# Reordered TensorE work and a split, reversed last group in `finish_attention`

A Trainium2 kernel in raw Bass, reviewed for correctness before it was run.

## The reference

~~~python
import numpy as np
import jax
import jax.numpy as jnp
def _softmax(x, axis=-1):
    return jax.nn.softmax(x, axis=axis)
def _gelu(x):
    return jax.nn.gelu(x, approximate=True)
def _silu(x):
    return jax.nn.silu(x)
def _sigmoid(x):
    return jax.nn.sigmoid(x)
def _layernorm(x, axis=-1, eps=1e-05):
    m = jnp.mean(x, axis=axis, keepdims=True)
    v = jnp.var(x, axis=axis, keepdims=True)
    return (x - m) / jnp.sqrt(v + eps)
def _scatter_add(tgt, idx, src, axis=0):
    return tgt.at[idx].add(src)
def _segment_sum(src, seg, n):
    return jax.ops.segment_sum(src, seg, n)
kernel_name = 'mk_gnn_preln_d2_gnn_r8_91cdb6'
def setup_inputs(seed: int=0):
    np.random.seed(seed)
    _w = jnp.asarray
    def _rec_inputs():
        import jax
        import jax.numpy as jnp
        _gk = jax.random.key(seed)
        x = -0.000202 + 1 * jax.random.normal(jax.random.fold_in(_gk, 1), (6250, 128), jnp.float32)
        _s = jax.random.randint(jax.random.fold_in(_gk, 2), (100000,), 0, 6250, jnp.int32)
        _d = jax.random.randint(jax.random.fold_in(_gk, 3), (100000,), 0, 6250, jnp.int32)
        _loop = jnp.arange(6250, dtype=jnp.int32)
        src = jnp.concatenate([_s, _d, _loop])
        dst = jnp.concatenate([_d, _s, _loop])
        _o = jnp.argsort(dst, stable=True)
        src = src[_o]
        dst = dst[_o]
        edge_attr_50 = jax.random.uniform(jax.random.fold_in(_gk, 11), (206250, 50), jnp.float32, 0.0, 1)
        edge_type_3 = jax.random.randint(jax.random.fold_in(_gk, 13), (206250,), 0, 3, jnp.int32)
        node_type_3 = jax.random.randint(jax.random.fold_in(_gk, 14), (6250,), 0, 3, jnp.int32)
        return (x, src, dst, edge_attr_50, edge_type_3, node_type_3)
    x, src, dst, edge_attr_50, edge_type_3, node_type_3 = _rec_inputs()
    def _L0_gnn_setup():
        import jax, jax.numpy as jnp
        import numpy as np
        N = 6250
        E = 100000
        IN_C = 128
        OUT_C = 128
        N_TYPES = 3
        NEG_SLOPE = 0.2
        key = jax.random.key(seed)
        ks = jax.random.split(key, 10)
        x = jax.random.normal(ks[0], (N, IN_C), dtype=jnp.float32)
        edge_index = jax.random.randint(ks[1], (2, E), 0, N, dtype=jnp.int32)
        edge_type = jax.random.randint(ks[2], (E,), 0, N_TYPES, dtype=jnp.int32)
        node_type = jax.random.randint(ks[3], (N,), 0, 3, dtype=jnp.int32)
        s = 1.0 / np.sqrt(IN_C)
        emb_table = jax.random.normal(ks[4], (3, IN_C), dtype=jnp.float32)
        W = jax.random.normal(ks[5], (N_TYPES, IN_C, OUT_C), dtype=jnp.float32) * s
        att_src = jax.random.normal(ks[6], (N_TYPES, OUT_C), dtype=jnp.float32) * s
        att_dst = jax.random.normal(ks[7], (N_TYPES, OUT_C), dtype=jnp.float32) * s
        bias = jax.random.normal(ks[8], (N_TYPES, OUT_C), dtype=jnp.float32) * 0.01
        return {'x': x, 'edge_index': edge_index, 'edge_type': edge_type, 'node_type': node_type, 'emb_table': emb_table, 'W': W, 'att_src': att_src, 'att_dst': att_dst, 'bias': bias}
    _L0_gnn_all = _L0_gnn_setup()
    _L0_gnn_in = {k: v for k, v in _L0_gnn_all.items() if k in ('emb_table', 'W', 'att_src', 'att_dst', 'bias')}
    del _L0_gnn_all
    def _L1_gnn_setup():
        import jax, jax.numpy as jnp
        import numpy as np
        N_NODES = 6250
        N_EDGES = 200000
        HIDDEN = 128
        N_RBF = 50
        def _linear_init(key, fan_in, fan_out):
            kw, kb = jax.random.split(key)
            bound = 1.0 / np.sqrt(fan_in)
            W = jax.random.uniform(kw, (fan_in, fan_out), minval=-bound, maxval=bound, dtype=jnp.float32)
            b = jax.random.uniform(kb, (fan_out,), minval=-bound, maxval=bound, dtype=jnp.float32)
            return (W, b)
        key = jax.random.key(seed)
        ks = jax.random.split(key, 9)
        x = jax.random.normal(ks[0], (N_NODES, HIDDEN), dtype=jnp.float32)
        edge_index = jax.random.randint(ks[1], (2, N_EDGES), 0, N_NODES, dtype=jnp.int32)
        edge_attr = jax.random.uniform(ks[2], (N_EDGES, N_RBF), dtype=jnp.float32)
        fW1, fb1 = _linear_init(ks[3], N_RBF, HIDDEN)
        fW2, fb2 = _linear_init(ks[4], HIDDEN, HIDDEN)
        dW, db = _linear_init(ks[5], HIDDEN, HIDDEN)
        uW1, ub1 = _linear_init(ks[6], HIDDEN, HIDDEN)
        uW2, ub2 = _linear_init(ks[7], HIDDEN, HIDDEN)
        return {'x': x, 'edge_index': edge_index, 'edge_attr': edge_attr, 'fW1': fW1, 'fb1': fb1, 'fW2': fW2, 'fb2': fb2, 'dW': dW, 'db': db, 'uW1': uW1, 'ub1': ub1, 'uW2': uW2, 'ub2': ub2}
    _L1_gnn_all = _L1_gnn_setup()
    _L1_gnn_in = {k: v for k, v in _L1_gnn_all.items() if k in ('fW1', 'fb1', 'fW2', 'fb2', 'dW', 'db', 'uW1', 'ub1', 'uW2', 'ub2')}
    del _L1_gnn_all
    return {'x': x, 'src': src, 'dst': dst, 'edge_attr_50': edge_attr_50, 'edge_type_3': edge_type_3, 'node_type_3': node_type_3, 'L0_gnn_emb_table': _L0_gnn_in['emb_table'], 'L0_gnn_W': _L0_gnn_in['W'], 'L0_gnn_att_src': _L0_gnn_in['att_src'], 'L0_gnn_att_dst': _L0_gnn_in['att_dst'], 'L0_gnn_bias': _L0_gnn_in['bias'], 'L1_gnn_fW1': _L1_gnn_in['fW1'], 'L1_gnn_fb1': _L1_gnn_in['fb1'], 'L1_gnn_fW2': _L1_gnn_in['fW2'], 'L1_gnn_fb2': _L1_gnn_in['fb2'], 'L1_gnn_dW': _L1_gnn_in['dW'], 'L1_gnn_db': _L1_gnn_in['db'], 'L1_gnn_uW1': _L1_gnn_in['uW1'], 'L1_gnn_ub1': _L1_gnn_in['ub1'], 'L1_gnn_uW2': _L1_gnn_in['uW2'], 'L1_gnn_ub2': _L1_gnn_in['ub2']}
def reference(x, src, dst, edge_attr_50, edge_type_3, node_type_3, L0_gnn_emb_table, L0_gnn_W, L0_gnn_att_src, L0_gnn_att_dst, L0_gnn_bias, L1_gnn_fW1, L1_gnn_fb1, L1_gnn_fW2, L1_gnn_fb2, L1_gnn_dW, L1_gnn_db, L1_gnn_uW1, L1_gnn_ub1, L1_gnn_uW2, L1_gnn_ub2):
    import jax
    import jax.numpy as jnp
    def _L0_gnn_ref(x, edge_index, edge_type, node_type, emb_table, W, att_src, att_dst, bias):
        import jax, jax.numpy as jnp
        import numpy as np
        N = 6250
        E = 100000
        IN_C = 128
        OUT_C = 128
        N_TYPES = 3
        NEG_SLOPE = 0.2
        n = x.shape[0]
        x = x + emb_table[node_type]
        src, dst = (edge_index[0], edge_index[1])
        out_sum = jnp.zeros((n, OUT_C), dtype=x.dtype)
        for t in range(N_TYPES):
            xw = x @ W[t]
            a_s = xw @ att_src[t]
            a_d = xw @ att_dst[t]
            mask = edge_type == t
            e_raw = jax.nn.leaky_relu(a_s[src] + a_d[dst], NEG_SLOPE)
            e_self = jax.nn.leaky_relu(a_s + a_d, NEG_SLOPE)
            e_masked = jnp.where(mask, e_raw, -jnp.inf)
            m = jnp.maximum(jax.ops.segment_max(e_masked, dst, num_segments=n), e_self)
            m = jax.lax.stop_gradient(m)
            w_edge = jnp.where(mask, jnp.exp(e_raw - m[dst]), 0.0)
            w_self = jnp.exp(e_self - m)
            denom = jax.ops.segment_sum(w_edge, dst, num_segments=n) + w_self
            num = jax.ops.segment_sum(w_edge[:, None] * xw[src], dst, num_segments=n) + w_self[:, None] * xw
            out_sum = out_sum + num / denom[:, None] + bias[t]
        return out_sum
    def _L1_gnn_ref(x, edge_index, edge_attr, fW1, fb1, fW2, fb2, dW, db, uW1, ub1, uW2, ub2):
        import jax, jax.numpy as jnp
        import numpy as np
        N_NODES = 6250
        N_EDGES = 200000
        HIDDEN = 128
        N_RBF = 50
        def _linear_init(key, fan_in, fan_out):
            kw, kb = jax.random.split(key)
            bound = 1.0 / np.sqrt(fan_in)
            W = jax.random.uniform(kw, (fan_in, fan_out), minval=-bound, maxval=bound, dtype=jnp.float32)
            b = jax.random.uniform(kb, (fan_out,), minval=-bound, maxval=bound, dtype=jnp.float32)
            return (W, b)
        src, dst = (edge_index[0], edge_index[1])
        filters = jax.nn.silu(edge_attr @ fW1 + fb1) @ fW2 + fb2
        messages = (x[src] @ dW + db) * filters
        aggregated = jax.ops.segment_sum(messages, dst, num_segments=x.shape[0])
        upd = jax.nn.silu(aggregated @ uW1 + ub1) @ uW2 + ub2
        return x + upd
    edge_index = jnp.stack([src, dst])
    h = jnp.maximum(_layernorm(x, axis=-1), 0.0)
    x = x + _L0_gnn_ref(h, edge_index, edge_type_3, node_type_3, L0_gnn_emb_table, L0_gnn_W, L0_gnn_att_src, L0_gnn_att_dst, L0_gnn_bias)
    h = jnp.maximum(_layernorm(x, axis=-1), 0.0)
    x = x + _L1_gnn_ref(h, edge_index, edge_attr_50, L1_gnn_fW1, L1_gnn_fb1, L1_gnn_fW2, L1_gnn_fb2, L1_gnn_dW, L1_gnn_db, L1_gnn_uW1, L1_gnn_ub1, L1_gnn_uW2, L1_gnn_ub2)
    return x
_drawn_inputs = setup_inputs
def setup_inputs(seed=0):
    import zlib
    import numpy as np
    out = dict(_drawn_inputs(seed))
    spreads = {}
    factors = {'edge_attr_50': 5.857,
     'L0_gnn_bias': 5.754,
     'L1_gnn_db': 5.845,
     'L1_gnn_ub1': 8.0,
     'L1_gnn_ub2': 3.478}
    for name, (base, spread) in spreads.items():
        noise = np.random.default_rng([zlib.crc32(name.encode()), seed]).standard_normal(out[name].shape)
        drawn = base * np.exp(spread * noise) if base else spread * noise
        out[name] = jnp.asarray(drawn.astype(out[name].dtype))
    for name, factor in factors.items():
        out[name] = (out[name] * factor).astype(out[name].dtype)
    return out
~~~

## The kernel before

This version passed the check below.

Parts that the change does not touch are left out, as marked.

~~~python
import numpy as np
import concourse.bass as bass
from concourse import mybir
from contextlib import ExitStack
N, D, NT, RBF = 6250, 128, 3, 50
E = 206250
P = 128
CH = 6
UE = CH * P
SL = 6
NU = -(-E // (UE * SL)) * SL
TURNS = NU // SL
UNITS = -(-E // UE)
REST = UNITS - (TURNS - 1) * SL
REST_CH = -(-(E - (UNITS - 1) * UE) // P)
EP = NU * UE
W = 32
KEYS = NT * W
G = 7
TILES = -(-N // P)
GROUPS = TILES // G
GN = G * P
NP = TILES * P
NW = NP + W
PASSES = NP // W
ROW = D + 1 + NT
TQ = NU // 3
SLOPE = 0.2
EPS = 1e-5
STEP = 2.0 ** 50
# ... lines 31 to 33 left out
ALU, ACT, AX = mybir.AluOpType, mybir.ActivationFunctionType, mybir.AxisListType
# ... lines 35 to 37 left out
class Held:
    def __init__(self, nc, ctx):
        sb = lambda name, shape, dt=fp32: ctx.enter_context(nc.sbuf_tensor(name, shape, dt))
# ... lines 41 to 76 left out
def prepare(nc, h, a, acc, state, typ, table, project):
    with ExitStack() as ctx:
        sb = lambda name, shape, dt=fp32: ctx.enter_context(nc.sbuf_tensor("pr_" + name, shape, dt))
        pb = lambda name, n=1024: ctx.enter_context(nc.psum_tensor("pr_" + name, [P, n], fp32))
        sem = lambda name: ctx.enter_context(nc.semaphore("pr_" + name))
# ... lines 82 to 221 left out
        def _(dve):
# ... lines 223 to 262 left out
            dve.wait_ge(dst_in, 16)
            nc.vector.tensor_reduce(out=lim[:, 0, :], in_=raw[:, :, :], op=ALU.min, axis=AX.X).then_inc(s_dst, 1)
            nc.vector.tensor_reduce(out=lim[:, 1, :], in_=raw[:, :, :], op=ALU.max, axis=AX.X).then_inc(s_lims, 1)
            nc.vector.tensor_copy(h.dst[:, :, :], raw[:, :, :]).then_inc(s_dst, 1)
            dve.wait_ge(s_weights, 1)
# ... lines 268 to 272 left out
            group(1, 1, 0, (0, 0, True))
            dve.wait_ge(s_turned, 1)
            for k, op in enumerate((ALU.min, ALU.max)):
                nc.vector.tensor_reduce(out=col[0:TQ, k, :], in_=ps_l[0:TQ, k * 512:k * 512 + 3 * P].rearrange("u (q p) -> u q p", q=3),
# ... lines 277 to 289 left out
            dve.wait_ge(s_steps, 2)
            nc.vector.tensor_reduce(out=top[:, :], in_=span[:, :], op=ALU.max, axis=AX.X).then_inc(s_steps, 1)
            dve.wait_ge(s_steps, 3)
            nc.vector.tensor_scalar(h.wide[:, :], top[:, :], W - 0.5, None, ALU.is_gt).then_inc(s_steps, 1)
            dve.wait_ge(s_steps, 4)
            nc.vector.tensor_scalar(h.narrow[:, :], h.wide[:, :], -1.0, 1.0, ALU.mult, ALU.add)
            nc.vector.tensor_scalar(h.passes[:, :], h.wide[:, :], PASSES - 1.0, 1.0, ALU.mult, ALU.add)
            turned(g, False)
STEPS = 8
def start_pass(nc, dve, h, r, steps, key_ready, begun, rel, typ=None, less_key=None):
    done = [0]
    def link(ins):
# ... lines 302 to 318 left out
    if less_key is not None:
        nc.vector.tensor_scalar(less_key, rel, -1.0, -STEP, ALU.add, ALU.mult).then_inc(key_ready, 1)
    else:
        nc.vector.tensor_scalar(h.key[:, :, :], rel, -1.0, None, ALU.add).then_inc(key_ready, 1)
    dve.wait_ge(key_ready, r + 1)
    dve.sem_inc(begun, 1)
# ... lines 325 to 344 left out
LOAD = 3
LOADS = SL // LOAD
def first_indices(sp, a, idx, idx_in):
    for v in range(LOADS):
        sp.dma_start(idx[v][:, :], a["src"][v, :, 0:P // 2, :]).then_inc(idx_in[v], 16)
def load_indices(sp, a, h, idx, idx_in, gathered, landed, also=lambda r, i, v: None):
    def read(r, i, v, count=SL):
        s = min(v * LOAD + LOAD, count) - 1
# ... lines 353 to 370 left out
    sp.sem_inc(landed, 1)
def gather_units(pool, h, table, xg, width, idx, idx_in, gathered, xg_free, pool_turn):
    with pool.Fori(0, pass_count(pool, h)) as r:
        def turn(i, first, count):
            for s in range(count):
                if s % LOAD == 0:
                    pool.wait_ge(idx_in[s // LOAD], 16 * (r * TURNS + i + 1))
                pool.wait_ge(xg_free, r * UNITS + (XS if first else i * SL + s + 1))
                pool.sem_inc(pool_turn, 1)
                for c in range(chunks_of(i, s)):
# ... lines 381 to 383 left out
XS = 6
assert XS == SL
def attention_edges(nc, h, a, acc, state, typ, table, project):
    with ExitStack() as ctx:
        sb = lambda name, shape, dt=fp32: ctx.enter_context(nc.sbuf_tensor("ae_" + name, shape, dt))
        pb = lambda name, n=512: ctx.enter_context(nc.psum_tensor("ae_" + name, [P, n], fp32))
        sem = lambda name: ctx.enter_context(nc.semaphore("ae_" + name))
# ... lines 391 to 408 left out
        HALF = CH // 2 * KEYS
# ... lines 410 to 424 left out
        def den_row(eng, t):
            eng.dma_start(project.den[0:TILES, t, :], state[64:65, t, 0:NP].rearrange("o (j p) -> o j p", p=P)).then_inc(den_out[t], 16)
        @block.sync
        def _(sp):
# ... lines 429 to 440 left out
        def _(act):
# ... lines 442 to 448 left out
            with act.Fori(0, pass_count(act, h)) as r:
# ... lines 450 to 471 left out
                def elsewhere(s, unit):
                    keys = less_key[:, bass.ds(unit, 1), :].rearrange("p o c -> p (o c)")
                    for c in range(CH):
                        nc.scalar.activation(off[:, s % 2, c, :], h.iota, ACT.Square, bias=keys[:, c:c + 1], scale=STEP)
                def turn(i, first, count):
                    for s in range(count):
                        n = r * UNITS + i * SL + s + 1
# ... lines 479 to 505 left out
        def _(pe):
# ... lines 507 to 517 left out
            with pe.Fori(0, pass_count(pe, h)) as r:
# ... lines 519 to 527 left out
                def back(n, fresh):
# ... lines 529 to 532 left out
                    nc.tensor.matmul(ps_a[64:65, KEYS:2 * KEYS], by_key[:, D:D + 1], h.ident[0:KEYS, 0:KEYS], start=True, stop=True).then_inc(s_back, 1)
                def turned(n):
                    pe.wait_ge(s_high, n)
                    nc.tensor.transpose(ps_tz[0:KEYS, 0:P], high[:, :], h.ident).then_inc(s_turned, 1)
                def targets(n, base, fresh):
                    if not fresh:
# ... lines 539 to 544 left out
                def maxima(n, s):
                    pe.wait_ge(s_rise, n)
                    nc.tensor.matmul(ps_m[s % 2][:, 0:2 * KEYS], h.less_row32[0:64, :], rise[:, :, :].rearrange("p a k -> p (a k)"),
                                     start=True, stop=True).then_inc(s_less, 1)
                def turn(i, first, count):
                    base = bases(nc, mybir.EngineType.PE, h, i * SL, count)
                    for s in range(count):
# ... lines 552 to 587 left out
        def _(dve):
            nc.vector.memset(rise[:, :, :], 0.0).then_inc(rise_zero, 1)
            with dve.Fori(0, pass_count(dve, h)) as r:
                def types(unit):
                    of = typ[:, bass.ds(unit, 1), :].rearrange("p o c -> p (o c)")
                    nc.vector.tensor_tensor(oh3[:, :, :], of.unsqueeze(2).to_broadcast([P, CH, NT]),
                                            h.iota[:, 0:NT].unsqueeze(1).to_broadcast([P, CH, NT]), ALU.is_equal).then_inc(s_oh, 1)
                def score(n, s, i):
                    dve.wait_ge(gathered[s], landed_by(r, i, s))
                    dve.wait_ge(s_oh, n)
                    nc.vector.tensor_tensor(pick[:, :, :], oh3[:, :, :], xg[:, s % XS, :, D + 1:ROW], ALU.mult).then_inc(s_pick, 1)
                    dve.wait_ge(s_pick, n)
                    nc.vector.tensor_reduce(out=sc[:, s % 2, :], in_=pick[:, :, :], op=ALU.add, axis=AX.X).then_inc(s_score, 1)
                def mask(n, s):
                    dve.wait_ge(s_raw, n)
                    nc.vector.scalar_tensor_tensor(out=scores, in0=off[:, s % 2, :, :].rearrange("p (h c) k -> p h (c k)", h=2), scalar=-1.0,
                                                   in1=scores, op0=ALU.mult, op1=ALU.add).then_inc(s_masked, 1)
                def leaky(n, s):
                    dve.wait_ge(s_upper, n)
                    nc.vector.scalar_tensor_tensor(out=by_half[s % 3], in0=scores, scalar=SLOPE, in1=upper[:, :].rearrange("p (h k) -> p h k", h=2),
                                                   op0=ALU.mult, op1=ALU.add).then_inc(s_leaky, 1)
                def highest(n, s):
                    dve.wait_ge(s_leaky, n)
                    nc.vector.tensor_reduce(out=high[:, :], in_=by_chunk[s % 3].rearrange("p c k -> p k c"), op=ALU.max, axis=AX.X).then_inc(s_high, 1)
                def highest_key(n):
                    dve.wait_ge(s_turned, n)
                    nc.vector.tensor_reduce(out=high_k[:, :], in_=ps_tz[0:KEYS, 0:P], op=ALU.max, axis=AX.X).then_inc(s_highk, 1)
                def raise_max(n, base):
                    m = state[32:33, :, bass.ds(base, W)]
                    new, fall = rise[32:33, 0, :], rise[32:33, 1, :]
                    dve.wait_ge(s_z, n)
                    nc.vector.tensor_tensor(kv(new), kv(ps_z[32:33, 0:KEYS]), m, ALU.max).then_inc(s_new, 1)
                    dve.wait_ge(s_new, n)
                    nc.vector.tensor_tensor(kv(fall), kv(new), m, ALU.subtract).then_inc(s_rise, 1)
                    dve.wait_ge(s_rise, n)
                    nc.vector.tensor_tensor(m, m, kv(new), ALU.max)
                def subtract(n, s):
                    dve.wait_ge(s_less, n)
                    nc.vector.tensor_tensor(by_chunk[s % 3], by_chunk[s % 3], less_max[s % 2].unsqueeze(1).to_broadcast([P, CH, KEYS]),
                                            ALU.add).then_inc(s_sub, 1)
                def scale(n, s, base, fresh, final):
                    win = bass.ds(base, W)
# ... lines 630 to 636 left out
                def add_sums(n, base, final):
# ... lines 638 to 641 left out
                    nc.vector.tensor_tensor(acc[:, :, win], acc[:, :, win], kv(ps_a[:, 0:KEYS]), ALU.add)
                    nc.vector.tensor_tensor(state[64:65, :, win], state[64:65, :, win], kv(ps_a[64:65, KEYS:2 * KEYS]), ALU.add).then_inc(s_den, 1)
                def step(n, s, i, unit, base, stages, fresh, late=0):
                    look, chain, weigh, rescaled, merge = (k in stages for k in range(5))
                    if weigh:
# ... lines 647 to 662 left out
                    if chain:
                        highest(n - 1, s - 1)
                def turn(i, first, count):
                    back = 0 if first else 4
                    base = bases(nc, mybir.EngineType.DVE, h, i * SL - back, count - 2 + back)
# ... lines 668 to 671 left out
                with dve.If(r < 1), dve.Fori(0, GROUPS) as g:
                    dve.wait_ge(row_out, NT * g + 2 * NT)
                    own = state[32:33, :, bass.ds(g * GN, GN)]
                    nc.vector.scalar_tensor_tensor(out=own, in0=own, scalar=SLOPE, in1=own, op0=ALU.mult, op1=ALU.max).then_inc(row_max, 1)
                turns(dve, turn)
                base = bases(nc, mybir.EngineType.DVE, h, UNITS - 4, 4)
# ... lines 678 to 682 left out
            for t in range(1, NT):
                nc.vector.tensor_tensor(project.bias[:, 0, :], project.bias[:, 0, :], project.bias[:, t, :], ALU.add).then_inc(project.summed, 1)
                dve.wait_ge(project.summed, t)
HALVES = ((0, 4), (4, G))
PAIRS = ((0, 1), (2, 3), (4, 5), (6,))
class Project:
    def __init__(self, nc, ctx):
        sb = lambda name, shape: ctx.enter_context(nc.sbuf_tensor("pj_" + name, shape, fp32))
        self.w, self.dw, self.bias = sb("w", [P, NT, D]), sb("dw", [P, D]), sb("bias", [P, NT, D])
        self.den = sb("den", [TILES, NT, P])
        self.loaded, self.summed, self.first_in, self.firsts, self.pairs = (
            ctx.enter_context(nc.semaphore("pj_" + k)) for k in "loaded summed first_in firsts pairs".split())
    def load(self, sp, a):
        sp.dma_start(self.w[:, :, :], a["L0_gnn_W"].rearrange("t i o -> i t o")).then_inc(self.loaded, 16)
        sp.dma_start(self.dw[:, :], a["L1_gnn_dW"][:, :]).then_inc(self.loaded, 16)
        sp.dma_start(self.bias[:, :, :], a["L0_gnn_bias"].rearrange("(o t) f -> o t f", o=1).to_broadcast([P, NT, D])).then_inc(self.loaded, 16)
    def part(self, j, t):
        k = j % G
        if t == 0:
# ... lines 702 to 709 left out
    def first(self, nc, acc, g, half):
        for k in range(*HALVES[half]):
            last = self.product(nc, acc, g * G + k, 0)
        last.then_inc(self.firsts, 1)
    def pair(self, nc, acc, n):
        g, q = divmod(n, len(PAIRS))
        for k in PAIRS[q]:
            for t in range(1, NT):
                last = self.product(nc, acc, g * G + k, t)
        last.then_inc(self.pairs, 1)
class Sources:
    def __init__(self, nc, ctx):
        self.idx = [ctx.enter_context(nc.sbuf_tensor(f"ce_idx{v}", [P, LOAD * CH], i32)) for v in range(LOADS)]
        self.idx_in = [ctx.enter_context(nc.semaphore(f"ce_idx_in{v}")) for v in range(LOADS)]
RUNS = ((0, 1), (2, 3), (4, 5, 6))
def part_counts():
    order = [(g * G + k, t) for g in range(GROUPS) for run in RUNS for t in range(1 if g else 0, NT) for k in run]
    return {part: n + 1 for n, part in enumerate(order)}
def finish_attention(nc, h, a, acc, table, y, project, sources):
    with ExitStack() as ctx:
        sb = lambda name, shape, dt=fp32: ctx.enter_context(nc.sbuf_tensor("fa_" + name, shape, dt))
        pb = lambda name: ctx.enter_context(nc.psum_tensor("fa_" + name, [P, 1024], fp32))
        sem = lambda name: ctx.enter_context(nc.semaphore("fa_" + name))
        r, db = sb("r", [P, NT, TILES]), sb("db", [P, D])
        x, relu, hd = sb("x", [P, GROUPS - 1, G, D]), sb("relu", [P, 2, G, D]), sb("hd", [P, 2, G, D])
        scaled = sb("scaled", [P, 2, G, D])
        stats, moments = sb("stats", [P, G, 6]), sb("moments", [P, G, 2])
        dev, inv, shift, eps = sb("dev", [P, G]), sb("inv", [P, G]), sb("shift", [P, G]), sb("eps", [P, 1])
        ht = sb("ht", [P, GN])
        ps_h, ps_m = pb("ps_h"), pb("ps_m")
        ps_den = ps_m[:, 0:NT * TILES].rearrange("p (t j) -> p t j", t=NT)
        x_in, stored = ([sem(f"{k}{s}") for s in range(n)] for k, n in (("x_in", GROUPS), ("stored", 2)))
        (s_den, s_inverted, db_in, epsilon, s_bias, s_xb, s_scaled, s_part, s_stats, s_var,
         s_dev, s_inv, s_shift, s_relu, s_y, s_turned, s_ht, s_hd, s_hdc) = (sem(k) for k in (
             "den inverted db_in eps bias xb scaled part stats var dev inv shift relu y turned ht hd hdc").split())
        parts = part_counts()
        block = ctx.enter_context(nc.Block())
        def rows(g):
            return x[:, g - 1, :, :] if g else h.first_x
        @block.sync
        def _(sp):
            def load_x(g):
                sp.dma_start(rows(g), a["x"][g, :, :, :]).then_inc(x_in[g], 16)
            def store(g):
                sp.wait_ge(s_hdc, g + 1)
                sp.dma_start(table[g * GN:(g + 1) * GN, :].rearrange("(t p) r -> p t r", p=P), hd[:, g % 2, :, :]).then_inc(stored[g % 2], 16)
            for g in range(1, 4):
                load_x(g)
            sp.dma_start(db[:, :], a["L1_gnn_db"].rearrange("(o f) -> o f", o=1).to_broadcast([P, D])).then_inc(db_in, 16)
            for g in range(4, GROUPS):
                load_x(g)
            first_indices(sp, a, sources.idx, sources.idx_in)
            for g in range(GROUPS):
                store(g)
            for s in range(2):
                sp.wait_ge(stored[s], 16 * ((GROUPS + 1 - s) // 2))
        @block.gpsimd
        def _(pool):
            def add_bias(g):
                if g:
                    pool.wait_ge(x_in[g], 16)
                else:
                    pool.wait_ge(project.first_in, 16)
                for a0, a1 in HALVES:
                    nc.gpsimd.tensor_tensor(rows(g)[:, a0:a1, :], rows(g)[:, a0:a1, :],
                                            project.bias[:, 0, :].unsqueeze(1).to_broadcast([P, a1 - a0, D]),
                                            ALU.add).then_inc(s_bias if g else s_xb, 1)
            def add_scaled(g):
                for k, (a0, a1) in enumerate(HALVES):
                    pool.wait_ge(s_bias, 2 * g - 1 + k)
                    pool.wait_ge(s_scaled, 2 * g - 1 + k)
                    nc.gpsimd.tensor_tensor(rows(g)[:, a0:a1, :], rows(g)[:, a0:a1, :], scaled[:, g % 2, a0:a1, :], ALU.add).then_inc(s_xb, 1)
            def add_relu(g):
                pool.wait_ge(s_relu, 2 * g + 2)
                nc.gpsimd.tensor_tensor(y[:, g, :, :], rows(g), relu[:, g % 2, :, :], ALU.add).then_inc(s_y, 1)
            pool.wait_ge(project.summed, NT - 1)
            for g in range(4):
                add_bias(g)
            add_scaled(1)
            for g in range(GROUPS - 1):
                if g + 2 < GROUPS:
                    add_scaled(g + 2)
                add_relu(g)
                if g + 4 < GROUPS:
                    add_bias(g + 4)
        @block.tensor
        def _(pe):
            def first(g, k):
                if g == 1:
                    pe.wait_ge(s_part, max(parts[j, 0] for j in range(*HALVES[k])))
                else:
                    pe.wait_ge(s_scaled, 2 * (g - 1) - 1 + k)
                project.first(nc, acc, g, k)
            def pair(n):
                g, q = divmod(n - 2, len(PAIRS))
                pe.wait_ge(s_part, max(parts[g * G + k, NT - 1] for k in PAIRS[q]))
                project.pair(nc, acc, n)
            def turn(g, k):
                a0, a1 = HALVES[k]
                pe.wait_ge(s_relu, 2 * g + k + 1)
                if g:
                    pe.wait_ge(s_ht, 2 * g - 1 + k)
                for j in range(a0, a1):
                    last = nc.tensor.transpose(ps_h[:, j * P:(j + 1) * P], relu[:, g % 2, j, :], h.ident)
                last.then_inc(s_turned, 1)
            def messages(g):
                for k, (a0, a1) in enumerate(HALVES):
                    pe.wait_ge(s_ht, 2 * g + k + 1)
                    if g:
                        pe.wait_ge(s_hdc, g)
                    else:
                        pe.wait_ge(s_inverted, 2)
                    for j in range(a0, a1):
                        last = nc.tensor.matmul(ps_m[:, j * P:(j + 1) * P], ht[:, j * P:(j + 1) * P], project.dw[:, :], start=True, stop=True)
                    last.then_inc(s_hd, 1)
            for t in range(NT):
                last = nc.tensor.transpose(ps_den[:, t, :], project.den[:, t, :], h.ident[0:TILES, 0:TILES])
            last.then_inc(s_den, 1)
            project.first(nc, acc, 0, 1)
            for n in range(2, 4):
                pair(n)
            for k in range(2):
                first(1, k)
            for k in range(2):
                first(2, k)
            for g in range(GROUPS):
                more = range(4 * (g + 1), 4 * min(g + 2, GROUPS))
                for n in more[:-1]:
                    pair(n)
                turn(g, 0)
                for n in more[-1:]:
                    pair(n)
                turn(g, 1)
                if g + 3 < GROUPS:
                    for k in range(2):
                        first(g + 3, k)
                messages(g)
        @block.scalar
        def _(act):
            def scale_first(g, k):
                act.wait_ge(project.firsts, 2 * g + k + 1)
                act.wait_ge(s_inverted, 1 if g == 1 else 2)
                if g > 2:
                    act.wait_ge(s_xb, 2 * (g - 2) + k + 1)
                for j in range(*HALVES[k]):
                    last = nc.scalar.activation(scaled[:, g % 2, j, :], project.part(g * G + j, 0), ACT.Identity, scale=r[:, 0, g * G + j:g * G + j + 1])
                last.then_inc(s_scaled, 1)
            act.wait_ge(epsilon, 1)
            for k in range(2):
                scale_first(1, k)
            for g in range(GROUPS):
                if g + 2 < GROUPS:
                    scale_first(g + 2, 0)
                act.wait_ge(s_var, g + 1)
                nc.scalar.activation(dev[:, :], moments[:, :, 1], ACT.Sqrt, bias=eps[:, :]).then_inc(s_dev, 1)
                if g + 2 < GROUPS:
                    scale_first(g + 2, 1)
                act.wait_ge(s_shift, g + 1)
                if g > 1:
                    act.wait_ge(s_y, g - 1)
                for a0, a1 in HALVES:
                    for j in range(a0, a1):
                        last = nc.scalar.activation(relu[:, g % 2, j, :], rows(g)[:, j, :], ACT.Relu, bias=shift[:, j:j + 1], scale=inv[:, j:j + 1])
                    last.then_inc(s_relu, 1)
                for k, (a0, a1) in enumerate(HALVES):
                    act.wait_ge(s_turned, 2 * g + k + 1)
                    if g:
                        act.wait_ge(s_hd, 2 * g - 1 + k)
                    nc.scalar.copy(ht[:, a0 * P:a1 * P], ps_h[:, a0 * P:a1 * P]).then_inc(s_ht, 1)
        @block.vector
        def _(dve):
            def combine(g, run):
                for t in range(1 if g else 0, NT):
                    for k in run:
                        j = g * G + k
                        half = 1 if k < HALVES[0][1] else 2
                        if t == 0:
                            dve.wait_ge(project.firsts, 2 * g + half)
                        if t == 1:
                            dve.wait_ge(project.pairs, project.pair_of(j) + 1)
                        if t == (1 if g else 0):
                            dve.wait_ge(s_xb, 2 * g + half)
                        else:
                            dve.wait_ge(s_part, parts[j, t - 1])
                        nc.vector.scalar_tensor_tensor(out=rows(g)[:, k, :], in0=project.part(j, t), scalar=r[:, t, j:j + 1], in1=rows(g)[:, k, :],
                                                       op0=ALU.mult, op1=ALU.add).then_inc(s_part, 1)
            def store_messages(g):
                dve.wait_ge(s_hd, 2 * g + 2)
                if g > 1:
                    dve.wait_ge(stored[g % 2], 16 * (g // 2))
                nc.vector.tensor_tensor(hd[:, g % 2, :, :], ps_m[:, 0:GN].rearrange("p (t f) -> p t f", t=G),
                                        db[:, :].unsqueeze(1).to_broadcast([P, G, D]), ALU.add).then_inc(s_hdc, 1)
            def group(g):
                for run in RUNS:
                    for k in run:
                        dve.wait_ge(s_part, parts[g * G + k, NT - 1])
                        last = nc.vector.bn_stats(stats[:, k, :], rows(g)[:, k, :])
                last.then_inc(s_stats, 1)
                dve.wait_ge(s_stats, g + 1)
                for j in range(G):
                    last = nc.vector.bn_aggr(moments[:, j, :], stats[:, j, :])
                last.then_inc(s_var, 1)
                if g == 0:
                    nc.vector.reciprocal(r[:, :, 2 * G:TILES], ps_den[:, :, 2 * G:TILES]).then_inc(s_inverted, 1)
                    dve.wait_ge(db_in, 16)
                    dve.wait_ge(s_inverted, 2)
                if g + 1 < GROUPS:
                    combine(g + 1, RUNS[0])
                dve.wait_ge(s_dev, g + 1)
                nc.vector.reciprocal(inv[:, :], dev[:, :]).then_inc(s_inv, 1)
                dve.wait_ge(s_inv, g + 1)
                nc.vector.scalar_tensor_tensor(out=shift[:, :], in0=moments[:, :, 0], scalar=-1.0, in1=inv[:, :],
                                               op0=ALU.mult, op1=ALU.mult).then_inc(s_shift, 1)
                if g:
                    store_messages(g - 1)
                if g + 1 < GROUPS:
                    for run in RUNS[1:]:
                        combine(g + 1, run)
            nc.vector.memset(eps[:, :], EPS).then_inc(epsilon, 1)
            dve.wait_ge(s_den, 1)
            nc.vector.reciprocal(r[:, :, 0:2 * G], ps_den[:, :, 0:2 * G]).then_inc(s_inverted, 1)
            dve.wait_ge(s_inverted, 1)
            for run in RUNS:
                combine(0, run)
            for g in range(GROUPS):
                group(g)
            g = GROUPS - 1
            dve.wait_ge(s_relu, 2 * g + 2)
            nc.vector.tensor_tensor(y[:, g, :, :], rows(g), relu[:, g % 2, :, :], ALU.add)
            store_messages(g)
def convolution_edges(nc, h, a, acc, update, table, sources):
    with ExitStack() as ctx:
        sb = lambda name, shape, dt=fp32: ctx.enter_context(nc.sbuf_tensor("ce_" + name, shape, dt))
        pb = lambda name, n=1024: ctx.enter_context(nc.psum_tensor("ce_" + name, [P, n], fp32))
        sem = lambda name: ctx.enter_context(nc.semaphore("ce_" + name))
        H = UE // 2
        fw1, fb1, fw2, fb2 = sb("fw1", [RBF, D]), sb("fb1", [D, 1]), sb("fw2", [D, D]), sb("fb2", [P, D])
        xg = sb("xg", [P, XS, CH, D])
        ea = sb("ea", [RBF, LOADS, LOAD * UE])
        hid = sb("hid", [P, 2, UE])
        msg = sb("msg", [P, 3, CH, D])
        hot = sb("hot", [P, 3, CH, W])
        rel = h.plan
        ps_h = pb("ps_h")
        ps_f = [pb(f"ps_f{b}") for b in range(2)]
        ps_a = [pb(f"ps_a{b}", 512) for b in range(2)]
        sem_landed = sem("landed")
        gathered = [sem(f"gathered{s}") for s in range(XS)]
        ea_in = [sem(f"ea_in{v}") for v in range(LOADS)]
        (w_in, pool_turn, steps, key_ready, begun, cleared, s_hid, s_act, s_flt, s_bias, s_msg, s_sum, s_acc) = (
            sem("c_" + k) for k in "w_in pool_turn steps key_ready begun cleared hid act flt bias msg sum acc".split())
        block = ctx.enter_context(nc.Block())
        @block.sync
        def _(sp):
            sp.dma_start(fw1[:, :], a["L1_gnn_fW1"][:, :]).then_inc(w_in, 16)
            sp.dma_start(fb1[:, :], a["L1_gnn_fb1"].rearrange("(f o) -> f o", o=1)).then_inc(w_in, 16)
            sp.dma_start(fw2[:, :], a["L1_gnn_fW2"][:, :]).then_inc(w_in, 16)
            sp.dma_start(fb2[:, :], a["L1_gnn_fb2"].rearrange("(o f) -> o f", o=1).to_broadcast([P, D])).then_inc(w_in, 16)
            update.load(sp, a)
            def attributes(r, i, v):
                sp.wait_ge(s_hid, r * UNITS + (XS if isinstance(i, int) and i == 0 else (i - 1) * SL + LOAD * (v + 1) + XS))
                sp.dma_start(ea[:, v, :],
                             a["edge_attr_50"][:, 0:10, bass.ds((i * LOADS + v) * LOAD * UE, LOAD * UE)]).then_inc(ea_in[v], 16)
            load_indices(sp, a, h, sources.idx, sources.idx_in, gathered, sem_landed, attributes)
        @block.scalar
        def _(act):
            act.wait_ge(w_in, 64)
            with act.Fori(0, pass_count(act, h)) as r:
                def turn(i, first, count):
                    for s in range(count):
                        n, b = r * UNITS + i * SL + s + 1, s % 2
# ... lines 981 to 983 left out
                        nc.scalar.activation(hid[:, b, :].rearrange("p (k e) -> p k e", k=2), ps_h[:, :].rearrange("p (k e) -> p k e", k=2)[:, :, 0:H],
                                             ACT.Silu, bias=fb1[:, :]).then_inc(s_act, 1)
                turns(act, turn)
        @block.gpsimd
# ... lines 988 to 990 left out
        def _(pe):
            pe.sem_inc(s_hid, XS)
            pe.wait_ge(w_in, 64)
            with pe.Fori(0, pass_count(pe, h)) as r:
# ... lines 995 to 1002 left out
                def sums(n, s, fresh, count=CH):
# ... lines 1004 to 1008 left out
                    last.then_inc(s_sum, 1)
                def turn(i, first, count):
                    for s in range(count):
                        n = r * UNITS + i * SL + s + 1
# ... lines 1013 to 1031 left out
        def _(dve):
# ... lines 1033 to 1037 left out
            with dve.Fori(0, pass_count(dve, h)) as r:
                def one_hot(unit, s):
                    keys = h.key[:, bass.ds(unit, 1), :].rearrange("p o c -> p (o c)")
                    nc.vector.tensor_tensor(hot[:, s % 3, :, :], h.iota[:, 0:W].unsqueeze(1).to_broadcast([P, CH, W]),
                                            keys.unsqueeze(2).to_broadcast([P, CH, W]), ALU.is_equal)
                def messages(n, s, i):
                    filt = ps_f[s % 2][:, 0:CH * D].rearrange("p (c f) -> p c f", c=CH)
                    dve.wait_ge(s_flt, n)
                    nc.vector.tensor_tensor(filt, filt, fb2[:, :].unsqueeze(1).to_broadcast([P, CH, D]), ALU.add).then_inc(s_bias, 1)
                    dve.wait_ge(s_bias, n)
                    dve.wait_ge(gathered[s], landed_by(r, i, s))
                    nc.vector.tensor_tensor(msg[:, s % 3, :, :], filt, xg[:, s % XS, :, :], ALU.mult).then_inc(s_msg, 1)
                def merge(n, s, base, fresh):
                    dve.wait_ge(s_sum, n)
                    if not fresh:
                        dve.wait_ge(s_acc, n - 1)
                    win = bass.ds(base, W)
                    nc.vector.tensor_tensor(acc[:, win], acc[:, win], ps_a[s % 2][:, 0:W], ALU.add).then_inc(s_acc, 1)
                def turn(i, first, count):
                    back = 0 if first else 4
                    base = bases(nc, mybir.EngineType.DVE, h, i * SL - back, count - 4 + back)
# ... lines 1059 to 1075 left out
class Update:
    def __init__(self, nc, ctx):
        sb = lambda name, shape: ctx.enter_context(nc.sbuf_tensor("up_" + name, shape, fp32))
        self.w1, self.b1, self.w2, self.b2 = sb("w1", [D, D]), sb("b1", [D, 1]), sb("w2", [D, D]), sb("b2", [P, D])
        self.loaded = ctx.enter_context(nc.semaphore("up_loaded"))
    def load(self, sp, a):
        sp.dma_start(self.w1[:, :], a["L1_gnn_uW1"][:, :]).then_inc(self.loaded, 16)
        sp.dma_start(self.b1[:, :], a["L1_gnn_ub1"].rearrange("(f o) -> f o", o=1)).then_inc(self.loaded, 16)
        sp.dma_start(self.w2[:, :], a["L1_gnn_uW2"][:, :]).then_inc(self.loaded, 16)
        sp.dma_start(self.b2[:, :], a["L1_gnn_ub2"].rearrange("(o f) -> o f", o=1).to_broadcast([P, D])).then_inc(self.loaded, 16)
def finish(nc, h, acc, update, y, out):
    with ExitStack() as ctx:
        sb = lambda name, shape, dt=fp32: ctx.enter_context(nc.sbuf_tensor("fi_" + name, shape, dt))
        pb = lambda name: ctx.enter_context(nc.psum_tensor("fi_" + name, [P, 1024], fp32))
        sem = lambda name: ctx.enter_context(nc.semaphore("fi_" + name))
# ... lines 1091 to 1096 left out
        def _(sp):
            with sp.Fori(0, GROUPS) as g:
                sp.wait_ge(s_y, g + 1)
                sp.dma_start(out[bass.ds(g * GN, GN), :].rearrange("(t p) f -> p t f", p=P),
                             y[:, bass.ds(g, 1), :, :].rearrange("p o t f -> p (o t) f")).then_inc(out_done, 16)
            sp.wait_ge(out_done, 16 * GROUPS)
        @block.tensor
        def _(pe):
# ... lines 1105 to 1109 left out
            def second_product(g, s, fresh):
                pe.wait_ge(s_hid, g + 1)
                if not fresh:
                    pe.wait_ge(s_y, g - 1)
                for j in range(G):
                    last = nc.tensor.matmul(ps_y[s][:, j * P:(j + 1) * P], hid[:, s, j * P:(j + 1) * P], update.w2[:, :], start=True, stop=True)
# ... lines 1116 to 1127 left out
        def _(act):
            act.wait_ge(update.loaded, 64)
            def hidden(g, s, fresh):
# ... lines 1131 to 1133 left out
                nc.scalar.activation(hid[:, s, :].rearrange("p (k n) -> p k n", k=2), ps_u[s][:, :].rearrange("p (k n) -> p k n", k=2)[:, :, 0:half],
                                     ACT.Silu, bias=update.b1[:, :]).then_inc(s_hid, 1)
            hidden(0, 0, True)
            hidden(1, 1, True)
# ... lines 1138 to 1142 left out
        def _(dve):
            dve.wait_ge(update.loaded, 64)
            def add_bias(g):
                of = y[:, bass.ds(g, 1), :, :].rearrange("p o t f -> p (o t) f")
                nc.vector.tensor_tensor(of, of, update.b2[:, :].unsqueeze(1).to_broadcast([P, G, D]), ALU.add).then_inc(s_bias, 1)
            def add_update(g, s):
                dve.wait_ge(s_v, g + 1)
                dve.wait_ge(s_bias, g + 1)
                of = y[:, bass.ds(g, 1), :, :].rearrange("p o t f -> p (o t f)")
                nc.vector.tensor_tensor(of, of, ps_y[s][:, 0:GN], ALU.add).then_inc(s_y, 1)
            add_bias(0)
            with dve.Fori(0, (GROUPS - 1) // 2) as i:
# ... lines 1155 to 1158 left out
def program(nc, a, out):
    table0 = nc.dram_tensor("table0", (NP, ROW), fp32).ap()
    table1 = nc.dram_tensor("table1", (NP, D), fp32).ap()
    with ExitStack() as ctx:
        h = Held(nc, ctx)
        sums = ctx.enter_context(nc.sbuf_tensor("sums", [P, NT, NW], fp32))
        project, sources = Project(nc, ctx), Sources(nc, ctx)
        with ExitStack() as banks:
            with nc.sbuf_tensor("state", [P, NT, NW], fp32) as state, nc.sbuf_tensor("typ", [P, NU, CH], bf16) as typ:
                prepare(nc, h, a, sums, state, typ, table0, project)
                project.ring = banks.enter_context(nc.psum_tensor("ring", [P, 2048], fp32))
                attention_edges(nc, h, a, sums, state, typ, table0, project)
            y = ctx.enter_context(nc.sbuf_tensor("y", [P, GROUPS, G, D], fp32))
# ... lines 1172 to 1176 left out
def kernel(**inputs):
# ... lines 1178 to 1200 left out
    a = {k[3:]: nc.dram_tensor(k, v.shape, mybir.dt.from_np(v.dtype), kind="ExternalInput").ap() for k, v in arrays.items()}
    out = nc.dram_tensor("out_x", (NP, D), fp32, kind="ExternalOutput").ap()
# ... lines 1203 to 1206 left out
~~~

## The change

The change shortens the tail of `finish_attention`. TensorE issues the pair products earlier and moves `first(g + 3, k)` behind `messages(g)`. In the last group VectorE normalises the second half of the rows while ScalarE does the first half. Transposes, message products, bias adds and table stores for that group then run per half, second half first, so the first store leaves earlier and the residual add into `y` comes last.

~~~diff
--- before.py
+++ after.py
@@ -739,31 +739,33 @@
         ps_h, ps_m = pb("ps_h"), pb("ps_m")
         ps_den = ps_m[:, 0:NT * TILES].rearrange("p (t j) -> p t j", t=NT)
         x_in, stored = ([sem(f"{k}{s}") for s in range(n)] for k, n in (("x_in", GROUPS), ("stored", 2)))
         (s_den, s_inverted, db_in, epsilon, s_bias, s_xb, s_scaled, s_part, s_stats, s_var,
-         s_dev, s_inv, s_shift, s_relu, s_y, s_turned, s_ht, s_hd, s_hdc) = (sem(k) for k in (
-             "den inverted db_in eps bias xb scaled part stats var dev inv shift relu y turned ht hd hdc").split())
+         s_dev, s_inv, s_shift, s_relu, s_late, s_y, s_turned, s_ht, s_hd, s_hdc) = (sem(k) for k in (
+             "den inverted db_in eps bias xb scaled part stats var dev inv shift relu late y turned ht hd hdc").split())
         parts = part_counts()
         block = ctx.enter_context(nc.Block())
         def rows(g):
             return x[:, g - 1, :, :] if g else h.first_x
         @block.sync
         def _(sp):
             def load_x(g):
                 sp.dma_start(rows(g), a["x"][g, :, :, :]).then_inc(x_in[g], 16)
-            def store(g):
-                sp.wait_ge(s_hdc, g + 1)
-                sp.dma_start(table[g * GN:(g + 1) * GN, :].rearrange("(t p) r -> p t r", p=P), hd[:, g % 2, :, :]).then_inc(stored[g % 2], 16)
+            def store(g, a0=0, a1=G, late=0):
+                sp.wait_ge(s_hdc, g + 1 + late)
+                sp.dma_start(table[g * GN + a0 * P:g * GN + a1 * P, :].rearrange("(t p) r -> p t r", p=P), hd[:, g % 2, a0:a1, :]).then_inc(stored[g % 2], 16)
             for g in range(1, 4):
                 load_x(g)
             sp.dma_start(db[:, :], a["L1_gnn_db"].rearrange("(o f) -> o f", o=1).to_broadcast([P, D])).then_inc(db_in, 16)
             for g in range(4, GROUPS):
                 load_x(g)
             first_indices(sp, a, sources.idx, sources.idx_in)
-            for g in range(GROUPS):
+            for g in range(GROUPS - 1):
                 store(g)
+            for n, k in enumerate((1, 0)):
+                store(GROUPS - 1, *HALVES[k], n)
             for s in range(2):
-                sp.wait_ge(stored[s], 16 * ((GROUPS + 1 - s) // 2))
+                sp.wait_ge(stored[s], 16 * (GROUPS // 2 + 1 - s))
         @block.gpsimd
         def _(pool):
             def add_bias(g):
                 if g:
@@ -805,22 +807,25 @@
                 pe.wait_ge(s_part, max(parts[g * G + k, NT - 1] for k in PAIRS[q]))
                 project.pair(nc, acc, n)
             def turn(g, k):
                 a0, a1 = HALVES[k]
-                pe.wait_ge(s_relu, 2 * g + k + 1)
+                if g == GROUPS - 1 and k:
+                    pe.wait_ge(s_late, 2)
+                else:
+                    pe.wait_ge(s_relu, 2 * g + k + 1)
                 if g:
                     pe.wait_ge(s_ht, 2 * g - 1 + k)
                 for j in range(a0, a1):
                     last = nc.tensor.transpose(ps_h[:, j * P:(j + 1) * P], relu[:, g % 2, j, :], h.ident)
                 last.then_inc(s_turned, 1)
-            def messages(g):
-                for k, (a0, a1) in enumerate(HALVES):
-                    pe.wait_ge(s_ht, 2 * g + k + 1)
+            def messages(g, halves=(0, 1)):
+                for n, k in enumerate(halves):
+                    pe.wait_ge(s_ht, 2 * g + n + 1)
                     if g:
                         pe.wait_ge(s_hdc, g)
                     else:
                         pe.wait_ge(s_inverted, 2)
-                    for j in range(a0, a1):
+                    for j in range(*HALVES[k]):
                         last = nc.tensor.matmul(ps_m[:, j * P:(j + 1) * P], ht[:, j * P:(j + 1) * P], project.dw[:, :], start=True, stop=True)
                     last.then_inc(s_hd, 1)
             for t in range(NT):
                 last = nc.tensor.transpose(ps_den[:, t, :], project.den[:, t, :], h.ident[0:TILES, 0:TILES])
@@ -829,22 +834,28 @@
             for n in range(2, 4):
                 pair(n)
             for k in range(2):
                 first(1, k)
+            for n in range(4, 6):
+                pair(n)
             for k in range(2):
                 first(2, k)
-            for g in range(GROUPS):
-                more = range(4 * (g + 1), 4 * min(g + 2, GROUPS))
-                for n in more[:-1]:
-                    pair(n)
+            for g in range(GROUPS - 1):
+                at = len(PAIRS) * (g + 1)
+                pair(at + 2)
                 turn(g, 0)
-                for n in more[-1:]:
-                    pair(n)
+                pair(at + 3)
                 turn(g, 1)
+                if g + 2 < GROUPS:
+                    pair(at + 4)
+                    pair(at + 5)
+                messages(g)
                 if g + 3 < GROUPS:
                     for k in range(2):
                         first(g + 3, k)
-                messages(g)
+            for k in (1, 0):
+                turn(GROUPS - 1, k)
+            messages(GROUPS - 1, (1, 0))
         @block.scalar
         def _(act):
             def scale_first(g, k):
                 act.wait_ge(project.firsts, 2 * g + k + 1)
@@ -866,14 +877,16 @@
                     scale_first(g + 2, 1)
                 act.wait_ge(s_shift, g + 1)
                 if g > 1:
                     act.wait_ge(s_y, g - 1)
-                for a0, a1 in HALVES:
+                order = (0, 1) if g < GROUPS - 1 else (1, 0)
+                for a0, a1 in HALVES[:2 if g < GROUPS - 1 else 1]:
                     for j in range(a0, a1):
                         last = nc.scalar.activation(relu[:, g % 2, j, :], rows(g)[:, j, :], ACT.Relu, bias=shift[:, j:j + 1], scale=inv[:, j:j + 1])
                     last.then_inc(s_relu, 1)
-                for k, (a0, a1) in enumerate(HALVES):
-                    act.wait_ge(s_turned, 2 * g + k + 1)
+                for n, k in enumerate(order):
+                    a0, a1 = HALVES[k]
+                    act.wait_ge(s_turned, 2 * g + n + 1)
                     if g:
                         act.wait_ge(s_hd, 2 * g - 1 + k)
                     nc.scalar.copy(ht[:, a0 * P:a1 * P], ps_h[:, a0 * P:a1 * P]).then_inc(s_ht, 1)
         @block.vector
@@ -898,8 +911,24 @@
                 if g > 1:
                     dve.wait_ge(stored[g % 2], 16 * (g // 2))
                 nc.vector.tensor_tensor(hd[:, g % 2, :, :], ps_m[:, 0:GN].rearrange("p (t f) -> p t f", t=G),
                                         db[:, :].unsqueeze(1).to_broadcast([P, G, D]), ALU.add).then_inc(s_hdc, 1)
+            def late_rows(g):
+                a0, a1 = HALVES[1]
+                dve.wait_ge(s_y, g - 1)
+                dve.wait_ge(s_shift, g + 1)
+                for j in range(a0, a1):
+                    last = nc.vector.tensor_scalar(relu[:, g % 2, j, :], rows(g)[:, j, :], inv[:, j:j + 1], shift[:, j:j + 1], ALU.mult, ALU.add)
+                last.then_inc(s_late, 1)
+                dve.wait_ge(s_late, 1)
+                nc.vector.tensor_scalar(relu[:, g % 2, a0:a1, :], relu[:, g % 2, a0:a1, :], 0.0, None, ALU.max).then_inc(s_late, 1)
+            def late_messages(g):
+                dve.wait_ge(stored[g % 2], 16 * (g // 2))
+                for n, k in enumerate((1, 0)):
+                    a0, a1 = HALVES[k]
+                    dve.wait_ge(s_hd, 2 * g + n + 1)
+                    nc.vector.tensor_tensor(hd[:, g % 2, a0:a1, :], ps_m[:, a0 * P:a1 * P].rearrange("p (t f) -> p t f", t=a1 - a0),
+                                            db[:, :].unsqueeze(1).to_broadcast([P, a1 - a0, D]), ALU.add).then_inc(s_hdc, 1)
             def group(g):
                 for run in RUNS:
                     for k in run:
                         dve.wait_ge(s_part, parts[g * G + k, NT - 1])
@@ -919,8 +948,10 @@
                 nc.vector.reciprocal(inv[:, :], dev[:, :]).then_inc(s_inv, 1)
                 dve.wait_ge(s_inv, g + 1)
                 nc.vector.scalar_tensor_tensor(out=shift[:, :], in0=moments[:, :, 0], scalar=-1.0, in1=inv[:, :],
                                                op0=ALU.mult, op1=ALU.mult).then_inc(s_shift, 1)
+                if g == GROUPS - 1:
+                    late_rows(g)
                 if g:
                     store_messages(g - 1)
                 if g + 1 < GROUPS:
                     for run in RUNS[1:]:
@@ -933,11 +964,12 @@
                 combine(0, run)
             for g in range(GROUPS):
                 group(g)
             g = GROUPS - 1
-            dve.wait_ge(s_relu, 2 * g + 2)
+            late_messages(g)
+            dve.wait_ge(s_relu, 2 * g + 1)
+            dve.wait_ge(s_late, 2)
             nc.vector.tensor_tensor(y[:, g, :, :], rows(g), relu[:, g % 2, :, :], ALU.add)
-            store_messages(g)
 def convolution_edges(nc, h, a, acc, update, table, sources):
     with ExitStack() as ctx:
         sb = lambda name, shape, dt=fp32: ctx.enter_context(nc.sbuf_tensor("ce_" + name, shape, dt))
         pb = lambda name, n=1024: ctx.enter_context(nc.psum_tensor("ce_" + name, [P, n], fp32))
~~~

## The check

The check is the build for the chip, then a run in the instruction-level simulator with its race detector on. The run must end, and the outputs must be finite and agree with the reference within bounds. The ways it can end:

A. it passes
B. a data race: two accesses to the same memory (SBUF, PSUM or DRAM) that nothing orders, a PSUM bank conflict among them
C. a semaphore race: a wait that different increments can meet, or an increment or clear that is not ordered with a wait and can change what the wait sees
D. deadlock or hang: instructions wait on each other for ever, whether the build finds the cycle, the simulator stops, or the run times out
E. NaN or inf turns up in an output or on the way
F. wrong values: finite, but they differ from the reference by more than the check allows
G. a read of memory that was never written or still holds another tile's data, or an access out of bounds
H. the build refuses the kernel: no space, an operand or instruction that the hardware rules do not allow, or a check of the builder such as low-precision accumulation
I. the chip stops the program with an error

## The review, before the run

Sizes: TILES = 49, GROUPS = 7, so the last group is g = 6 and uses slot 0 of `relu`, `hd` and `stored`.

**Store completion (least trusted).** `for g in range(GROUPS - 1): store(g)` puts g = 0, 2, 4 on `stored[0]` and g = 1, 3, 5 on `stored[1]`. The two half stores of g = 6 also go to `stored[0]`. Totals are 5·16 = 80 and 3·16 = 48.

The closing wait is `sp.wait_ge(stored[s], 16 * (GROUPS // 2 + 1 - s))`. That is 16·4 = 64 for s = 0 and 16·3 = 48 for s = 1. The second is right; the first is one store short.

At that wait only 48 is guaranteed, through `late_messages`, which waits for `16 * (g // 2)` = 48. Both half stores are then outstanding on one semaphore, and nothing waits for the first before the second is issued. Either store, or a mix of their engine increments, can carry the count from 48 to 64. The Trainium skill, "DMA: Bandwidth & Descriptors", says completion is not FIFO per issuing engine and that a threshold shared by two DMAs in flight can pass before the earlier one has landed.

Elsewhere the visible code avoids this: `x_in` has one semaphore per load, and `stored` alternates by parity so that only one store per semaphore is in flight.

The consequence after the block is a memory race too. `convolution_edges` gathers rows of `table` and may reuse the SBUF of `hd`, while a half store may still be reading `hd` and writing the table. The ambiguous wait comes earlier in time than those accesses.

**Other counts, closed:**
- `s_hdc`: six from `store_messages(0..5)`, then 7 and 8. The stores wait for 6, 7 and 8. Safe.
- `s_relu`: ACT ends at 13; `turn(6, 0)` and the final add wait for 13; Pool waits for at most 12. Safe.
- `s_late`: reaches 2 on VectorE alone; `turn(6, 1)` and the final add wait for 2. Safe.
- `s_turned`, `s_ht`, `s_hd` in group 6: each goes 13 for half 1, then 14 for half 0. ACT's `order`, `messages(6, (1, 0))` and `late_messages` all use position n. The reuse waits `2 * g - 1 + k` refer to group 5, which still ran (0, 1). Safe.

**Pair order.** Before the loop come pairs 2 to 5; iterations g = 0..4 issue 4g+6 to 4g+9; g = 5 issues 26 and 27. Every pair occurs once, in order, and still waits for the parts of pair n − 2.

**Deadlock.** Pairs 4g+8 and 4g+9 wait for `combine(g + 1, RUNS[2])`. That needs pairs 4g+6 and 4g+7, already issued, and `store_messages(g - 1)`, fed by the previous iteration's `messages`. `first(g + 3)` behind `messages(g)` holds ACT only in iteration g + 1, and `messages(g)` needs only ACT's iteration g. No cycle.

**Buffers.** `late_rows` writes `relu[:, 0, 4:7]`. Pool's group-4 read is covered by `s_y` ≥ 5. The group-4 transposes are covered through `s_ht`, `messages(4)` and the `s_hd` ≥ 10 wait in `store_messages(4)`. ACT writes the disjoint rows 0 to 3. `inv` and `shift` are waited for.

**PSUM.** Half 0 is columns 0–511 and half 1 is columns 512–895, so VectorE or ACT reads one bank while TensorE writes the other. `messages(6)` waits for `s_hdc` ≥ 6 before overwriting `ps_m`.

**The `y` add** is now VectorE's last instruction with no increment. Pool's `add_relu(5)` already relied on the block end in the passing version.

**Shapes and numerics.** Half stores are [128, 3, 128] and [128, 4, 128] on both sides. Multiply-add then max with 0 is the same ReLU. The pointer scalars are fp32 [P, 1].

Chances: A 3%, B 36%, C 55%, D 2%, E 1%, F 1%, G 1%, H 1%, I 0%.

Forecast: C.

## The result

The version failed with a semaphore race.

~~~text
SemaphoreRace: SP (I-3707) waits for semaphore $197 fa_stored0 >= 64, which can be met by SP (I-3703) (incremented it to 64) and also by SP (I-3705) (incremented it to 80): on hardware the wait may pass after either.
~~~

## The repair

A later version passed the same check. Against the failing version:

~~~diff
--- before.py
+++ after.py
@@ -758,19 +758,19 @@
             sp.dma_start(db[:, :], a["L1_gnn_db"].rearrange("(o f) -> o f", o=1).to_broadcast([P, D])).then_inc(db_in, 16)
             for g in range(4, GROUPS):
                 load_x(g)
             first_indices(sp, a, sources.idx, sources.idx_in)
             for g in range(GROUPS - 1):
                 store(g)
             for n, k in enumerate((1, 0)):
                 store(GROUPS - 1, *HALVES[k], n)
             for s in range(2):
-                sp.wait_ge(stored[s], 16 * (GROUPS // 2 + 1 - s))
+                sp.wait_ge(stored[s], 16 * ((GROUPS + 1 - s) // 2 + 1 - s))
         @block.gpsimd
         def _(pool):
             def add_bias(g):
                 if g:
                     pool.wait_ge(x_in[g], 16)
                 else:
                     pool.wait_ge(project.first_in, 16)
                 for a0, a1 in HALVES:
                     nc.gpsimd.tensor_tensor(rows(g)[:, a0:a1, :], rows(g)[:, a0:a1, :],
~~~

## Why

The failing line is the closing wait of the SP block in `finish_attention`: `sp.wait_ge(stored[s], 16 * (GROUPS // 2 + 1 - s))`.

With GROUPS = 7 the stores on `stored[g % 2]` count as follows. The loop `for g in range(GROUPS - 1): store(g)` puts g = 0, 2, 4 on `stored[0]` and g = 1, 3, 5 on `stored[1]`, which brings each to 48. Then `for n, k in enumerate((1, 0)): store(GROUPS - 1, *HALVES[k], n)` issues two stores for g = 6, both on `stored[0]`. The first brings it to 64 and the second to 80.

The wait asks for 16 · (3 + 1 − 0) = 64 on slot 0 and 16 · (3 + 1 − 1) = 48 on slot 1. The version before used `16 * ((GROUPS + 1 - s) // 2)`, which also gives 64 and 48. So the change rewrote the formula without changing either value, while slot 0 went from four stores to five.

At the wait on `stored[0]` the count is known to have reached only 48. That follows from `dve.wait_ge(stored[g % 2], 16 * (g // 2))` in `late_messages`, which comes before the two `s_hdc` increments that release the half stores. SP issues the second half store after waiting for `s_hdc`, not for the first half store. Both can therefore be in flight, and either one's sixteen increments can carry the count from 48 to 64.

The message states this: the wait for "fa_stored0 >= 64" "can be met by SP (I-3703) (incremented it to 64) and also by SP (I-3705) (incremented it to 80)". By the count above, the two incrementing instructions are the half stores of g = 6. Slot 1 ends at 48 and waits for 48, and the message does not name it.

The repair changes that one line to `16 * ((GROUPS + 1 - s) // 2 + 1 - s)`. For s = 0 this is 16 · (4 + 1) = 80, and for s = 1 it is 16 · (3 + 1 − 1) = 48. Both are the full totals of their semaphores.

A wait for the total can only pass once every store on that semaphore has added its whole 16, whatever order the stores finish in. That cures the fault and does more than quiet the checker: SP now leaves the block only after all table stores have landed. The two half stores still share one semaphore, which is harmless because no wait asks for a value between 48 and 80.

Nothing else in the change was altered. The split stores, the pair order, `late_rows`, `late_messages` and the reversed half order stand as they were, and the version with them passed. The split stores supply the fifth store, and the threshold was the one thing changed for the check to pass.

The output shown holds this message alone. It does not settle whether a memory race on `table` or `hd` would have been reported as well.

## On a chip

It could do harm on a chip, though no chip run is shown. The Trainium skill, "DMA: Bandwidth & Descriptors", says DMAs do not complete in FIFO order per issuing engine and that a threshold shared by two in-flight DMAs can pass before the earlier one has fully landed; the wait for 64 could then pass with part of group 6 not yet in `table`. By the code, `table` feeds the gathers of the next phase, so stale rows could be read; whether timing or the end of the block would hide this is not shown.

## The review in hindsight

The review was right in cause, place and letter. The deciding step was counting stores per semaphore slot against the closing wait: "Totals are 5·16 = 80 and 3·16 = 48", against waits of 64 and 48. It then checked that nothing orders the two half stores, so the shortfall was ambiguous and not merely early.

The choice between B and C rested on "The ambiguous wait comes earlier in time than those accesses". The result agrees with the choice, though it does not show that this was the reason the semaphore race was the one reported.

The review did not evaluate the removed formula. That also gives 64 and 48, which would have shown directly that the threshold had stayed put while a store was added.

## What to carry to other kernels

When one DMA is split into several on the same semaphore, recount the total for each semaphore slot and compare it with every later wait, putting real numbers into both the old and the new formula. A rewritten expression can yield the old value. With two DMAs in flight on one semaphore, a wait for less than their combined total does not say that a given one of them has landed. Check that each such wait asks for the total of every transfer that can have been issued on that semaphore by then, or give each in-flight transfer its own semaphore.
